# Zero-filling of the two-row bias operand on GpSimd, in a raw-Bass GNN, GRU and layer-norm kernel with hand-written semaphores

A Trainium2 kernel in raw Bass, reviewed for correctness before it was run.

## The reference

~~~python
import numpy as np
import jax
import jax.numpy as jnp
def _softmax(x, axis=-1):
    return jax.nn.softmax(x, axis=axis)
def _gelu(x):
    return jax.nn.gelu(x, approximate=True)
def _silu(x):
    return jax.nn.silu(x)
def _sigmoid(x):
    return jax.nn.sigmoid(x)
def _layernorm(x, axis=-1, eps=1e-05):
    m = jnp.mean(x, axis=axis, keepdims=True)
    v = jnp.var(x, axis=axis, keepdims=True)
    return (x - m) / jnp.sqrt(v + eps)
def _scatter_add(tgt, idx, src, axis=0):
    return tgt.at[idx].add(src)
def _segment_sum(src, seg, n):
    return jax.ops.segment_sum(src, seg, n)
kernel_name = 'mk_adj_resnorm_d1_adj_r2_345b56'
def setup_inputs(seed: int=0):
    np.random.seed(seed)
    _w = jnp.asarray
    def _rec_inputs():
        import jax
        import jax.numpy as jnp
        _gk = jax.random.key(seed)
        x = -0.003407 + 1.001 * jax.random.normal(jax.random.fold_in(_gk, 1), (512, 128), jnp.float32)
        _a = jax.random.bernoulli(jax.random.fold_in(_gk, 2), 0.0078125, (512, 512))
        adj = _a.astype(jnp.int32)
        return (x, adj)
    x, adj = _rec_inputs()
    def _L0_gnn_setup():
        import jax, jax.numpy as jnp
        import numpy as np
        N = 512
        H = 128
        key = jax.random.key(seed)
        k1, k2, k3, k4, k5, k6, k7 = jax.random.split(key, 7)
        s = 1.0 / np.sqrt(H)
        node_features = jax.random.normal(k1, (N, H), dtype=jnp.float32)
        adjacency_matrix = jax.random.randint(k2, (N, N), 0, 2, dtype=jnp.int32)
        edge_table = jax.random.normal(k3, (N * N, H), dtype=jnp.float32)
        w_ih = jax.random.uniform(k4, (3 * H, H), minval=-s, maxval=s, dtype=jnp.float32)
        w_hh = jax.random.uniform(k5, (3 * H, H), minval=-s, maxval=s, dtype=jnp.float32)
        b_ih = jax.random.uniform(k6, (3 * H,), minval=-s, maxval=s, dtype=jnp.float32)
        b_hh = jax.random.uniform(k7, (3 * H,), minval=-s, maxval=s, dtype=jnp.float32)
        return {'node_features': node_features, 'adjacency_matrix': adjacency_matrix, 'edge_table': edge_table, 'w_ih': w_ih, 'w_hh': w_hh, 'b_ih': b_ih, 'b_hh': b_hh}
    _L0_gnn_all = _L0_gnn_setup()
    _L0_gnn_in = {k: v for k, v in _L0_gnn_all.items() if k in ('edge_table', 'w_ih', 'w_hh', 'b_ih', 'b_hh')}
    del _L0_gnn_all
    return {'x': x, 'adj': adj, 'L0_gnn_edge_table': _L0_gnn_in['edge_table'], 'L0_gnn_w_ih': _L0_gnn_in['w_ih'], 'L0_gnn_w_hh': _L0_gnn_in['w_hh'], 'L0_gnn_b_ih': _L0_gnn_in['b_ih'], 'L0_gnn_b_hh': _L0_gnn_in['b_hh']}
def reference(x, adj, L0_gnn_edge_table, L0_gnn_w_ih, L0_gnn_w_hh, L0_gnn_b_ih, L0_gnn_b_hh):
    import jax
    import jax.numpy as jnp
    def _L0_gnn_ref(node_features, adjacency_matrix, edge_table, w_ih, w_hh, b_ih, b_hh):
        import jax, jax.numpy as jnp
        import numpy as np
        N = 512
        H = 128
        n, h = node_features.shape
        T = edge_table.reshape(n, n, h)
        adj = adjacency_matrix.astype(node_features.dtype)
        agg = jnp.einsum('ij,jh,ijh->ih', adj, node_features, T)
        gi = agg @ w_ih.T + b_ih
        gh = node_features @ w_hh.T + b_hh
        ir, iz, in_ = jnp.split(gi, 3, axis=-1)
        hr, hz, hn = jnp.split(gh, 3, axis=-1)
        r = jax.nn.sigmoid(ir + hr)
        z = jax.nn.sigmoid(iz + hz)
        nn_ = jnp.tanh(in_ + r * hn)
        return (1.0 - z) * nn_ + z * node_features
    x = _layernorm(x + _L0_gnn_ref(x, adj, L0_gnn_edge_table, L0_gnn_w_ih, L0_gnn_w_hh, L0_gnn_b_ih, L0_gnn_b_hh), axis=-1)
    return x
_drawn_inputs = setup_inputs
def setup_inputs(seed=0):
    import zlib
    import numpy as np
    out = dict(_drawn_inputs(seed))
    spreads = {}
    factors = {'L0_gnn_b_ih': 3.521, 'L0_gnn_b_hh': 5.343}
    for name, (base, spread) in spreads.items():
        noise = np.random.default_rng([zlib.crc32(name.encode()), seed]).standard_normal(out[name].shape)
        drawn = base * np.exp(spread * noise) if base else spread * noise
        out[name] = jnp.asarray(drawn.astype(out[name].dtype))
    for name, factor in factors.items():
        out[name] = (out[name] * factor).astype(out[name].dtype)
    return out
~~~

## The kernel before

This version deadlocked:

~~~text
DeadlockException: Deadlock detected!
simulate(): machine quiescent with 41 timeline(s) still parked — deadlock:
  core 0 I-170: parked on SemWait { wait: SyncWait { sync_type: semaphore, id: 125, ant_name: Some("direct_indexed"), wait_mode: sem_ge_imm, wait_value: Some(2), wait_reg: None }, receive_overhead_ns: 8 }
  core 0 I-248: parked on SemWait { wait: SyncWait { sync_type: semaphore, id: 115, ant_name: Some("bias_zeroed"), wait_mode: sem_ge_imm, wait_value: Some(1), wait_reg: None }, receive_overhead_ns: 4 }
  core 0 I-398: parked on DeviceAcquire { device: Engine { engine: PE, component: WAIT_STAGE }, role: OTHER, parts: DeviceParts { mask: 65535, mode: 0 } }
  core 0 I-398: parked on SemWait { wait: SyncWait { sync_type: semaphore, id: 120, ant_name: Some("adj16_made"), wait_mode: sem_ge_imm, wait_value: Some(2), wait_reg: None }, receive_overhead_ns: 29 }
  core 0 I-399: parked on DeviceAcquire { device: Engine { engine: PE, component: WAIT_STAGE }, role: OTHER, parts: DeviceParts { mask: 65535, mode: 0 } }
  core 0 I-400: parked on DeviceAcquire { device: Engine { engine: PE, component: WAIT_STAGE }, role: OTHER, parts: DeviceParts { mask: 65535, mode: 0 } }
  core 0 I-401: parked on DeviceAcquire { device: Engine { engine: PE, component: WAIT_STAGE }, role: OTHER, parts: DeviceParts { mask: 65535, mode: 0 } }
  core 0 I-403: parked on DeviceAcquire { device: Engine { engine: PE, component: WAIT_STAGE }, role: OTHER, parts: DeviceParts { mask: 65535, mode: 0 } }
[cut]
~~~

~~~python
from contextlib import ExitStack
import concourse.bass as bass
from concourse import mybir
F32 = mybir.dt.float32
F32R = mybir.dt.float32r
F16 = mybir.dt.float16
I32 = mybir.dt.int32
ALU = mybir.AluOpType
ACT = mybir.ActivationFunctionType
AX = mybir.AxisListType
P = 128
TOP = 8
SLOTS = 2 * TOP
EDGE = 1024.0
DIRECT = 3
REST = SLOTS - DIRECT
WINDOWS = ((0, 2), (0, 4), (1, 5), (3, 7))
CHUNKS = WINDOWS[-1][1]
CHUNKS_PER_BANK = 3
BANK = 512
ROWS_PER_LOAD = 4
BUFFERS = 2
ACT_TARGETS = 10
EPS = 1e-5
def gnn_gru_norm(nc, x, x_t, adj_t, edge_table, w_ih_t, w_hh_t, b_ih, b_hh, out):
    N, H = x.shape
    NT = N // P
    G3 = 3 * H
    INVALID = N * N
    GATHERS = NT * DIRECT + CHUNKS
    XR = H + REST + 2
    COL_LIST, COL_BASE, COL_J = H, H + REST, H + REST + 1
    STRIDE = BANK // CHUNKS_PER_BANK
    BANKS = -(-CHUNKS // CHUNKS_PER_BANK)
    groups = [range(b * CHUNKS_PER_BANK, min((b + 1) * CHUNKS_PER_BANK, CHUNKS)) for b in range(BANKS)]
    BAD = 3 * NT + 1
    LOADS = N // ROWS_PER_LOAD
    with ExitStack() as ctx:
        def sb(name, shape, dt=F32):
            return ctx.enter_context(nc.sbuf_tensor(name, shape, dt))
        def psum(name, shape):
            return ctx.enter_context(nc.psum_tensor(name, shape, F32))
        def sem(name):
            return ctx.enter_context(nc.semaphore(name))
        adj_sb = sb("adj_sb", [P, NT, N], I32)
        x_sb = sb("x_sb", [P, NT, H])
        xT_sb = sb("xT_sb", [P, N])
        wih_sb = sb("wih_sb", [P, G3])
        whh_sb = sb("whh_sb", [P, G3])
        bias2 = sb("bias2", [2, BANK])
        ones2 = sb("ones2", [2, P])
        key_of_i = sb("key_of_i", [P, N])
        row_first = sb("row_first", [1, N], F16)
        row_last = sb("row_last", [1, N], F16)
        ones16 = sb("ones16", [1, P], F16)
        edge_diag = sb("edge_diag", [P, P], F16)
        minus_edge = sb("minus_edge", [1, 1])
        edge_n_1 = sb("edge_n_1", [1, 1])
        rank_odd = sb("rank_odd", [P, CHUNKS * P])
        rank_of = sb("rank_of", [P, CHUNKS])
        slot_iota = sb("slot_iota", [P, REST])
        flat_of_j = sb("flat_of_j", [P, NT])
        before = sb("before", [P, P])
        ones = sb("ones", [P, P])
        low = sb("low", [P, NT])
        high = sb("high", [P, NT])
        adj16 = sb("adj16", [P, NT, N], F16)
        keys0 = sb("keys0", [P, N])
        lists = sb("lists", [P, NT, SLOTS])
        last = sb("last", [P, NT, TOP])
        last_key = sb("last_key", [P, NT, TOP])
        is_new = sb("is_new", [P, NT, TOP])
        filled = sb("filled", [P, NT, SLOTS])
        idx_direct = sb("idx_direct", [P, NT, DIRECT], I32)
        rest_n = sb("rest_n", [P, NT])
        rest_end = sb("rest_end", [P, NT])
        x_rest = sb("x_rest", [P, NT, XR])
        base = sb("base", [P, NT])
        minus_mid = sb("minus_mid", [P, NT])
        half_sq = sb("half_sq", [P, NT])
        off_sq = sb("off_sq", [P, NT, 4 * P])
        rank_hot = sb("rank_hot", [P, NT, 4 * P])
        slot_of = sb("slot_of", [P, CHUNKS])
        flat_of_c = sb("flat_of_c", [P, CHUNKS])
        slot_key = sb("slot_key", [P, CHUNKS, REST])
        rest_key = sb("rest_key", [P, CHUNKS])
        idx_rest = sb("idx_rest", [P, CHUNKS], I32)
        edge = sb("edge", [P, GATHERS, H])
        prod = sb("prod", [P, GATHERS, H])
        high_part = sb("high_part", [P, NT * DIRECT, H], F32R)
        low_part = sb("low_part", [P, NT * DIRECT, H], F32R)
        off_i = sb("off_i", [P, 2, N])
        direct_hot = sb("direct_hot", [P, NT * DIRECT, N], F32R)
        rest_hot = sb("rest_hot", [P, CHUNKS, N])
        aggT = sb("aggT", [P, N])
        adj_sum = sb("adj_sum", [P, NT])
        adj_off = sb("adj_off", [P, 1])
        found = sb("found", [P, NT])
        scratch = sb("scratch", [P, NT * N])
        bad = sb("bad", [P, BAD])
        bad_n = sb("bad_n", [1, 1], I32)
        rz = sb("rz", [P, NT, 2 * H])
        rh = sb("rh", [P, NT, H])
        pre_n = sb("pre_n", [P, NT, H])
        n_gate = sb("n_gate", [P, NT, H])
        zx = sb("zx", [P, NT, H])
        x_part = sb("x_part", [P, NT, H])
        n_part = sb("n_part", [P, NT, H])
        y = sb("y", [P, NT, H])
        stats = sb("stats", [P, NT, 6])
        mv = sb("mv", [P, NT, 2])
        rstd = sb("rstd", [P, NT])
        shift = sb("shift", [P, NT])
        out_sb = sb("out_sb", [P, NT, H])
        warm = sb("warm", [P, 2])
        credit = sb("credit", [P, 2 * BUFFERS])
        half = sb("half", [P, 1])
        eps = sb("eps", [P, 1])
        std = sb("std", [P, NT])
        adj_f = sb("adj_f", [P, NT, N])
        table = sb("table", [P, BUFFERS, ROWS_PER_LOAD, NT * H])
        agg_ps = psum("agg_ps", [P, BANK])
        gru_ps = psum("gru_ps", [P, NT, BANK])
        rest_ps = psum("rest_ps", [P, BANKS, BANK])
        base_ps = rest_ps[:, BANKS - 1, BANK - 32:BANK - 32 + NT]
        bad_ps = rest_ps[0:1, 0, 0:BAD]
        first_ps = [None] + [gru_ps[:, t, :] for t in range(1, NT)]
        last_ps = [agg_ps[:]] + [rest_ps[:, t, :] for t in range(NT - 1)]
        assert len(groups[-1]) * STRIDE <= BANK - 32 and XR <= STRIDE
        assert BANKS >= BUFFERS + 1
        def chunk_ps(q, a, b):
            o = (q % CHUNKS_PER_BANK) * STRIDE
            return rest_ps[:, q // CHUNKS_PER_BANK, o + a:o + b]
        def group_ps(g, a, b):
            n = len(groups[g])
            return rest_ps[:, g, 0:n * STRIDE].rearrange("p (q c) -> p q c", q=n)[:, :, a:b]
        adj_loaded = [sem(f"adj_loaded{t}") for t in range(NT)]
        x_loaded, xT_loaded, w_loaded, bias_loaded = sem("x_loaded"), sem("xT_loaded"), sem("w_loaded"), sem("bias_loaded")
        key_of_i_ready, index_consts, rank_consts, edge_diag_ready, rows_ready = (
            sem("key_of_i_ready"), sem("index_consts"), sem("rank_consts"), sem("edge_diag_ready"), sem("rows_ready"))
        ones_ready, before_ready, bias_zeroed, ones2_ready, edge_zeroed = (
            sem("ones_ready"), sem("before_ready"), sem("bias_zeroed"), sem("ones2_ready"), sem("edge_zeroed"))
        scalars_ready, warm_ready, adj16_made, keys0_made, keys_summed = (
            sem("scalars_ready"), sem("warm_ready"), sem("adj16_made"), sem("keys0_made"), sem("keys_summed"))
        first_made, last_made, direct_indexed, last_key_made, is_new_made = (
            sem("first_made"), sem("last_made"), sem("direct_indexed"), sem("last_key_made"), sem("is_new_made"))
        lists_made, filled_made, rest_counted, found_counted, listed = (
            sem("lists_made"), sem("filled_made"), sem("rest_counted"), sem("found_counted"), sem("listed"))
        bases_summed, base_made, mid_made, half_sq_made, off_sq_made = (
            sem("bases_summed"), sem("base_made"), sem("mid_made"), sem("half_sq_made"), sem("off_sq_made"))
        x_rest_ready, rank_hot_made, group_compacted, slot_made, slot_key_made = (
            sem("x_rest_ready"), sem("rank_hot_made"), sem("group_compacted"), sem("slot_made"), sem("slot_key_made"))
        rest_indexed, prod_made, high_made, low_made, off_i_made = (
            sem("rest_indexed"), sem("prod_made"), sem("high_made"), sem("low_made"), sem("off_i_made"))
        direct_hot_act, direct_hot_dve, rest_hot_made, adj_off_made, bad_made = (
            sem("direct_hot_act"), sem("direct_hot_dve"), sem("rest_hot_made"), sem("adj_off_made"), sem("bad_made"))
        bad_counted, guard_ready, rest_end_made, agg_summed, aggT_ready = (
            sem("bad_counted"), sem("guard_ready"), sem("rest_end_made"), sem("agg_summed"), sem("aggT_ready"))
        gates_summed, rz_made, rh_made, pre_n_made, n_made = (
            sem("gates_summed"), sem("rz_made"), sem("rh_made"), sem("pre_n_made"), sem("n_made"))
        zx_made, x_part_made, n_part_made, y_made, stats_made = (
            sem("zx_made"), sem("x_part_made"), sem("n_part_made"), sem("y_made"), sem("stats_made"))
        mv_made, rstd_made, std_made, shift_made, out_made = (
            sem("mv_made"), sem("rstd_made"), sem("std_made"), sem("shift_made"), sem("out_made"))
        out_made_act, stored = (
            sem("out_made_act"), sem("stored"))
        gathered = [sem(f"gathered{g}") for g in range(GATHERS)]
        adj_f_made = sem("adj_f_made")
        table_loaded = [sem(f"table_loaded{b}") for b in range(BUFFERS)]
        table_free = [sem(f"table_free{b}") for b in range(BUFFERS)]
        weighted = [sem(f"weighted{b}") for b in range(BUFFERS)]
        rows_summed = [sem(f"rows_summed{b}") for b in range(BUFFERS)]
        rows_free = [sem(f"rows_free{b}") for b in range(BUFFERS)]
        out_rows = out.rearrange("(t p) h -> p t h", p=P)
        table_rows = edge_table.rearrange("(l r t p) h -> l r p t h", r=ROWS_PER_LOAD, t=NT, p=P)
        HALF = NT // 2
        block = ctx.enter_context(nc.Block())
        @block.sync
        def _(sp):
            for t in range(NT):
                sp.dma_start(adj_sb[:, t, :], adj_t[t * P:(t + 1) * P, :]).then_inc(adj_loaded[t], 16)
            sp.dma_start(xT_sb[:], x_t).then_inc(xT_loaded, 16)
            sp.dma_start(whh_sb[:], w_hh_t).then_inc(w_loaded, 16)
            sp.dma_start(x_sb[:], x.rearrange("(t p) h -> p t h", p=P)).then_inc(x_loaded, 16)
            sp.dma_start(wih_sb[:], w_ih_t).then_inc(w_loaded, 16)
            sp.wait_ge(guard_ready, 1)
            broken = sp.value_load(bad_n[0:1, 0:1], min_val=0, max_val=P)
            with sp.If(broken != 0):
                with sp.Fori(0, LOADS // BUFFERS) as step:
                    for b in range(BUFFERS):
                        sp.wait_ge(table_free[b], step + 1)
                        for r in range(ROWS_PER_LOAD):
                            src = table_rows[bass.ds(step * BUFFERS + b, 1), r, :, :, :].rearrange("l p t h -> (l p) t h")
                            sp.dma_start(table[:, b, r, :].rearrange("p (t h) -> p t h", t=NT), src).then_inc(table_loaded[b], 16)
            sp.wait_ge(out_made, HALF)
            sp.dma_start(out_rows[:, 0:HALF, :], out_sb[:, 0:HALF, :]).then_inc(stored, 16)
            sp.wait_ge(stored, 32)
        @block.gpsimd
        def _(pool):
            nc.gpsimd.iota(key_of_i[:], [[-1, N]], base=N + int(EDGE), channel_multiplier=0,
                           allow_small_or_imprecise_dtypes=True).then_inc(key_of_i_ready, 1)
            nc.gpsimd.memset(ones16[:], 1.0).then_inc(ones_ready, 1)
            nc.gpsimd.memset(ones[:], 1.0).then_inc(ones_ready, 1)
            nc.gpsimd.memset(edge_diag[:], 0.0).then_inc(ones_ready, 1)
            nc.gpsimd.memset(ones2[:], 1.0).then_inc(ones2_ready, 1)
            pool.wait_ge(ones_ready, 3)
            nc.gpsimd.affine_select(out=edge_diag[:], in_=edge_diag[:], compare_op=ALU.not_equal, fill=EDGE, base=0,
                                    pattern=[[1, P]], channel_multiplier=-1).then_inc(edge_diag_ready, 1)
            nc.gpsimd.iota(flat_of_j[:], [[P, NT]], base=INVALID + int(EDGE) * N, channel_multiplier=1,
                           allow_small_or_imprecise_dtypes=True).then_inc(index_consts, 1)
            nc.gpsimd.affine_select(out=before[:], in_=ones[:], compare_op=ALU.is_gt, fill=0.0, base=0,
                                    pattern=[[1, P]], channel_multiplier=-1).then_inc(before_ready, 1)
            nc.gpsimd.iota(rank_odd[:], [[2, CHUNKS * P]], base=1, channel_multiplier=0,
                           allow_small_or_imprecise_dtypes=True).then_inc(rank_consts, 1)
            nc.gpsimd.iota(rank_of[:], [[P, CHUNKS]], base=0, channel_multiplier=1,
                           allow_small_or_imprecise_dtypes=True).then_inc(rank_consts, 1)
            nc.gpsimd.iota(slot_iota[:], [[1, REST]], base=0, channel_multiplier=0,
                           allow_small_or_imprecise_dtypes=True).then_inc(rank_consts, 1)
            nc.gpsimd.iota(x_rest[:, :, COL_J], [[P, NT]], base=0, channel_multiplier=1,
                           allow_small_or_imprecise_dtypes=True).then_inc(x_rest_ready, 1)
            for t in range(NT):
                nc.gpsimd.memset(low[:, t:t + 1], float(WINDOWS[t][0] * P)).then_inc(rank_consts, 1)
                nc.gpsimd.memset(high[:, t:t + 1], float(WINDOWS[t][1] * P)).then_inc(rank_consts, 1)
            pool.wait_ge(edge_zeroed, 1)
            for t in range(NT):
                pool.wait_ge(direct_indexed, t + 1)
                for s in range(DIRECT):
                    g = t * DIRECT + s
                    nc.gpsimd.indirect_dma_start(
                        out=edge[:, g, :], out_offset=None, in_=edge_table,
                        in_offset=bass.IndirectOffsetOnAxis(ap=idx_direct[:, t, s:s + 1], axis=0),
                        bounds_check=N * N - 1, oob_is_err=False).then_inc(gathered[g], 16)
            for b, qs in enumerate(groups):
                pool.wait_ge(rest_indexed, b + 1)
                for q in qs:
                    g = NT * DIRECT + q
                    nc.gpsimd.indirect_dma_start(
                        out=edge[:, g, :], out_offset=None, in_=edge_table,
                        in_offset=bass.IndirectOffsetOnAxis(ap=idx_rest[:, q:q + 1], axis=0),
                        bounds_check=N * N - 1, oob_is_err=False).then_inc(gathered[g], 16)
            for t in range(NT):
                pool.wait_ge(rz_made, t + 1)
                nc.gpsimd.tensor_tensor(zx[:, t, :], rz[:, t, H:2 * H], x_sb[:, t, :], ALU.mult).then_inc(zx_made, 1)
                pool.wait_ge(zx_made, t + 1)
                nc.gpsimd.tensor_tensor(x_part[:, t, :], zx[:, t, :], x_sb[:, t, :], ALU.add).then_inc(x_part_made, 1)
        @block.scalar
        def _(act):
            act.wait_ge(scalars_ready, 4)
            nc.scalar.activation(warm[:, 0:1], half[:], ACT.Sigmoid).then_inc(warm_ready, 1)
            act.wait_ge(key_of_i_ready, 1)
            nc.scalar.activation(row_last[:], key_of_i[0:1, :], ACT.Identity, scale=-1.0, bias=edge_n_1[:]).then_inc(rows_ready, 1)
            nc.scalar.activation(row_first[:], key_of_i[0:1, :], ACT.Identity, bias=minus_edge[:]).then_inc(rows_ready, 1)
            for t in range(NT):
                act.wait_ge(adj_loaded[t], 16)
                nc.scalar.activation(adj16[:, t, :], adj_sb[:, t, :], ACT.Identity, accum_out=adj_sum[:, t:t + 1]).then_inc(adj16_made, 1)
                if t == 0:
                    act.wait_ge(bias_zeroed, 1)
                    act.dma_start(bias2[0:1, 0:G3], b_ih.rearrange("(a g) -> a g", a=1)).then_inc(bias_loaded, 16)
                    act.dma_start(bias2[1:2, 0:2 * H], b_hh[0:2 * H].rearrange("(a g) -> a g", a=1)).then_inc(bias_loaded, 16)
                    act.dma_start(bias2[1:2, G3:G3 + H], b_hh[2 * H:G3].rearrange("(a g) -> a g", a=1)).then_inc(bias_loaded, 16)
            def direct_target(g):
                t, s = divmod(g, DIRECT)
                act.wait_ge(direct_indexed, t + 1)
                nc.scalar.activation(off_i[:, g % 2, :], key_of_i[:], ACT.Abs, scale=-1.0, bias=lists[:, t, s:s + 1]).then_inc(off_i_made, 1)
                act.wait_ge(off_i_made, g + 1)
                nc.scalar.activation(direct_hot[:, g, :], off_i[:, g % 2, :], ACT.Relu, scale=-1.0, bias=ones[:, 0:1]).then_inc(direct_hot_act, 1)
            def high(t):
                gs = slice(t * DIRECT, (t + 1) * DIRECT)
                act.wait_ge(prod_made, t + 1)
                nc.scalar.copy(high_part[:, gs, :], prod[:, gs, :]).then_inc(high_made, 1)
            for g in range(4):
                direct_target(g)
            act.wait_ge(x_loaded, 16)
            nc.scalar.copy(x_rest[:, :, 0:H], x_sb[:]).then_inc(x_rest_ready, 1)
            act.wait_ge(mid_made, 1)
            act.wait_ge(rank_consts, 3 + 2 * NT)
            for t, (a, b) in enumerate(WINDOWS):
                nc.scalar.activation(off_sq[:, t, 0:(b - a) * P], rank_odd[:, a * P:b * P], ACT.Square, scale=0.5,
                                     bias=minus_mid[:, t:t + 1]).then_inc(off_sq_made, 1)
            high(0)
            for g in range(4, 6):
                direct_target(g)
            high(1)
            for g in range(6, 9):
                direct_target(g)
            high(2)
            for g in range(9, ACT_TARGETS):
                direct_target(g)
            high(3)
            nc.scalar.activation(scratch[:], adj_sb[:].rearrange("p t i -> p (t i)"), ACT.Square, bias=half[:],
                                 accum_out=adj_off[:]).then_inc(adj_off_made, 1)
            act.wait_ge(guard_ready, 1)
            broken = act.value_load(bad_n[0:1, 0:1], min_val=0, max_val=P)
            act.wait_ge(agg_summed, 1)
            with act.If(broken == 0):
                for t in range(NT):
                    nc.scalar.copy(aggT[:, t * P:(t + 1) * P], agg_ps[:, t * P:(t + 1) * P]).then_inc(aggT_ready, 1)
            with act.Else():
                with act.Fori(0, LOADS // BUFFERS) as step:
                    for b in range(BUFFERS):
                        act.wait_ge(rows_summed[b], step + 1)
                        nc.scalar.copy(aggT[:, bass.ds((step * BUFFERS + b) * ROWS_PER_LOAD, ROWS_PER_LOAD)],
                                       rest_ps[:, b, 0:ROWS_PER_LOAD]).then_inc(rows_free[b], 1)
                for b in range(BUFFERS):
                    act.wait_ge(rows_free[b], LOADS // BUFFERS + 1)
                nc.scalar.copy(warm[:, 1:2], half[:]).then_inc(aggT_ready, NT)
            def gates(t):
                act.wait_ge(gates_summed, t + 1)
                nc.scalar.activation(rz[:, t, :], gru_ps[:, t, 0:2 * H], ACT.Sigmoid).then_inc(rz_made, 1)
            def new(t):
                act.wait_ge(pre_n_made, t + 1)
                nc.scalar.activation(n_gate[:, t, :], pre_n[:, t, :], ACT.Tanh).then_inc(n_made, 1)
            gates(0)
            for t in range(1, NT):
                gates(t)
                new(t - 1)
            new(NT - 1)
            nc.scalar.activation(warm[:, 0:1], eps[:], ACT.Sqrt).then_inc(warm_ready, 1)
            act.wait_ge(mv_made, NT)
            nc.scalar.activation(std[:], mv[:, :, 1], ACT.Sqrt, bias=eps[:]).then_inc(std_made, 1)
            act.wait_ge(shift_made, 1)
            for t in range(HALF, NT):
                nc.scalar.activation(out_sb[:, t, :], y[:, t, :], ACT.Identity, scale=rstd[:, t:t + 1],
                                     bias=shift[:, t:t + 1]).then_inc(out_made_act, 1)
            act.wait_ge(out_made_act, NT - HALF)
            act.dma_start(out_rows[:, HALF:NT, :], out_sb[:, HALF:NT, :]).then_inc(stored, 16)
        @block.tensor
        def _(pe):
            def keys(t):
                pe.wait_ge(adj16_made, t + 1)
                for row, bank in ((row_last, last_ps[t]), (row_first, first_ps[t])):
                    if bank is not None:
                        nc.tensor.matmul(bank, edge_diag[:], adj16[:, t, :], start=True, stop=False)
                        nc.tensor.matmul(bank, ones16[:], row[:], start=False, stop=True).then_inc(keys_summed, 1)
            def gh(t):
                if t >= 1:
                    pe.wait_ge(first_made, t + 1)
                nc.tensor.matmul(gru_ps[:, t, :], ones2[:], bias2[:], start=True, stop=False, skip_group_check=True)
                lhs = xT_sb[:, t * P:(t + 1) * P]
                nc.tensor.matmul(gru_ps[:, t, 0:2 * H], lhs, whh_sb[:, 0:2 * H], start=False, stop=False, skip_group_check=True)
                nc.tensor.matmul(gru_ps[:, t, G3:G3 + H], lhs, whh_sb[:, 2 * H:G3], start=False, stop=False, skip_group_check=True)
            pe.wait_ge(ones_ready, 1)
            pe.wait_ge(rows_ready, 2)
            pe.wait_ge(edge_diag_ready, 1)
            for t in range(NT):
                if t >= 1:
                    pass
                keys(t)
            pe.wait_ge(ones2_ready, 1)
            pe.wait_ge(bias_loaded, 48)
            pe.wait_ge(xT_loaded, 16)
            pe.wait_ge(w_loaded, 32)
            gh(0)
            gh(1)
            pe.wait_ge(before_ready, 1)
            pe.wait_ge(rest_counted, 1)
            nc.tensor.matmul(base_ps, before[:], rest_n[:], start=True, stop=False, skip_group_check=True)
            for k in range(1, NT):
                mm = nc.tensor.matmul(base_ps[:, k:NT], ones[:], rest_n[:, 0:NT - k], start=False, stop=(k == NT - 1), skip_group_check=True)
            mm.then_inc(bases_summed, 1)
            gh(2)
            gh(3)
            pe.wait_ge(x_rest_ready, 4)
            for b, qs in enumerate(groups):
                for q in qs:
                    tiles = [t for t in range(NT) if WINDOWS[t][0] <= q < WINDOWS[t][1]]
                    pe.wait_ge(rank_hot_made, tiles[-1] + 1)
                    for t in tiles:
                        o = (q - WINDOWS[t][0]) * P
                        mm = nc.tensor.matmul(chunk_ps(q, 0, XR), rank_hot[:, t, o:o + P], x_rest[:, t, :],
                                              start=(t == tiles[0]), stop=(t == tiles[-1]))
                mm.then_inc(group_compacted, 1)
            for t in range(NT):
                pe.wait_ge(low_made, t + 1)
                pe.wait_ge(high_made, t + 1)
                for g in range(t * DIRECT, (t + 1) * DIRECT):
                    if g < ACT_TARGETS:
                        pe.wait_ge(direct_hot_act, g + 1)
                    else:
                        pe.wait_ge(direct_hot_dve, g + 1 - ACT_TARGETS)
                    nc.tensor.matmul(agg_ps[:], high_part[:, g, :], direct_hot[:, g, :], start=(g == 0), stop=False)
                    nc.tensor.matmul(agg_ps[:], low_part[:, g, :], direct_hot[:, g, :], start=False, stop=False)
            for q in range(CHUNKS):
                if q == CHUNKS - 2:
                    pe.wait_ge(prod_made, NT + CHUNKS_PER_BANK)
                    pe.wait_ge(bad_made, 4)
                    nc.tensor.matmul(bad_ps, ones[:, 0:1], bad[:], start=True, stop=True).then_inc(bad_counted, 1)
                pe.wait_ge(rest_hot_made, q + 1)
                pe.wait_ge(prod_made, NT + q + 1)
                mm = nc.tensor.matmul(agg_ps[:], prod[:, NT * DIRECT + q, :], rest_hot[:, q, :],
                                      start=False, stop=(q == CHUNKS - 1))
            mm.then_inc(agg_summed, 1)
            pe.wait_ge(guard_ready, 1)
            broken = pe.value_load(bad_n[0:1, 0:1], min_val=0, max_val=P)
            with pe.If(broken != 0):
                pe.wait_ge(adj_f_made, 1)
                with pe.Fori(0, LOADS // BUFFERS) as step:
                    for b in range(BUFFERS):
                        pe.wait_ge(weighted[b], step + 1)
                        pe.wait_ge(rows_free[b], step + 1)
                        for r in range(ROWS_PER_LOAD):
                            for t in range(NT):
                                i = (step * BUFFERS + b) * ROWS_PER_LOAD + r
                                mm = nc.tensor.matmul(rest_ps[:, b, r:r + 1], table[:, b, r, t * H:(t + 1) * H],
                                                      adj_f[:, t, bass.ds(i, 1)], start=(t == 0), stop=(t == NT - 1))
                        mm.then_inc(rows_summed[b], 1)
                        nc.tensor.matmul(rest_ps[0:1, BUFFERS, 0:1], ones[:, 0:1], ones[:, 0:1], start=True, stop=True).then_inc(table_free[b], 1)
            for t in range(NT):
                pe.wait_ge(aggT_ready, t + 1)
                nc.tensor.matmul(gru_ps[:, t, 0:G3], aggT[:, t * P:(t + 1) * P], wih_sb[:], start=False, stop=True,
                                 skip_group_check=True).then_inc(gates_summed, 1)
        @block.vector
        def _(dve):
            for value, at in ((-0.5, half), (EPS, eps), (-EDGE, minus_edge), (EDGE + N + 1, edge_n_1)):
                nc.vector.memset(at[:], value).then_inc(scalars_ready, 1)
            nc.vector.memset(edge[:], 0.0).then_inc(edge_zeroed, 1)
            n_keys = [0, 0]
            def first(t):
                if t == 0:
                    dve.wait_ge(adj_loaded[0], 16)
                    nc.vector.tensor_tensor(keys0[:], adj_sb[:, 0, :], key_of_i[:], ALU.mult).then_inc(keys0_made, 1)
                    dve.wait_ge(keys0_made, 1)
                    nc.vector.max(lists[:, 0, 0:TOP], keys0[:]).then_inc(first_made, 1)
                else:
                    dve.wait_ge(keys_summed, 2 * t + 1)
                    nc.vector.max(lists[:, t, 0:TOP], first_ps[t]).then_inc(first_made, 1)
            def last_ones(t):
                dve.wait_ge(keys_summed, max(2 * t, 1))
                nc.vector.max(last[:, t, :], last_ps[t]).then_inc(last_made, 1)
            def index(t):
                dve.wait_ge(first_made, t + 1)
                nc.vector.tensor_scalar(idx_direct[:, t, :], lists[:, t, 0:DIRECT], float(-N), flat_of_j[:, t:t + 1],
                                        ALU.mult, ALU.add).then_inc(direct_indexed, 1)
            dve.wait_ge(key_of_i_ready, 1)
            first(0)
            dve.wait_ge(index_consts, 1)
            index(0)
            for t in range(1, NT):
                first(t)
                last_ones(t - 1)
                index(t)
            last_ones(NT - 1)
            dve.wait_ge(last_made, NT)
            nc.vector.tensor_scalar(last_key[:], last[:], -1.0, 2 * EDGE + N + 1, ALU.mult, ALU.add).then_inc(last_key_made, 1)
            dve.wait_ge(last_key_made, 1)
            nc.vector.tensor_tensor(is_new[:], last_key[:], lists[:, :, TOP - 1:TOP].to_broadcast([P, NT, TOP]),
                                    ALU.is_lt).then_inc(is_new_made, 1)
            dve.wait_ge(is_new_made, 1)
            nc.vector.tensor_tensor(lists[:, :, TOP:SLOTS], last_key[:], is_new[:], ALU.mult).then_inc(lists_made, 1)
            dve.wait_ge(lists_made, 1)
            nc.vector.tensor_scalar(filled[:], lists[:], EDGE, None, ALU.is_gt).then_inc(filled_made, 1)
            nc.vector.tensor_copy(x_rest[:, :, COL_LIST:COL_LIST + REST], lists[:, :, DIRECT:SLOTS]).then_inc(x_rest_ready, 1)
            dve.wait_ge(filled_made, 1)
            nc.vector.tensor_reduce(rest_n[:], filled[:, :, DIRECT:SLOTS], AX.X, ALU.add).then_inc(rest_counted, 1)
            nc.vector.tensor_reduce(found[:], filled[:], AX.X, ALU.add).then_inc(found_counted, 1)
            dve.wait_ge(rest_counted, 1)
            nc.vector.scalar_tensor_tensor(out=half_sq[:], in0=rest_n[:], scalar=0.25, in1=rest_n[:],
                                           op0=ALU.mult, op1=ALU.mult).then_inc(half_sq_made, 1)
            dve.wait_ge(bases_summed, 1)
            nc.vector.scalar_tensor_tensor(out=minus_mid[:], in0=rest_n[:], scalar=-0.5, in1=base_ps,
                                           op0=ALU.mult, op1=ALU.subtract).then_inc(mid_made, 1)
            nc.vector.tensor_copy(x_rest[:, :, COL_BASE], base_ps).then_inc(x_rest_ready, 1)
            nc.vector.tensor_copy(base[:], base_ps).then_inc(base_made, 1)
            dve.wait_ge(base_made, 1)
            nc.vector.tensor_tensor(rest_end[:], base[:], rest_n[:], ALU.add).then_inc(rest_end_made, 1)
            def rank(t):
                w = (WINDOWS[t][1] - WINDOWS[t][0]) * P
                dve.wait_ge(off_sq_made, t + 1)
                nc.vector.tensor_scalar(rank_hot[:, t, 0:w], off_sq[:, t, 0:w], half_sq[:, t:t + 1], None,
                                        ALU.is_lt).then_inc(rank_hot_made, 1)
            def product(t):
                gs = slice(t * DIRECT, (t + 1) * DIRECT)
                for g in range(t * DIRECT, (t + 1) * DIRECT):
                    dve.wait_ge(gathered[g], 16)
                nc.vector.tensor_tensor(prod[:, gs, :], edge[:, gs, :], x_sb[:, t:t + 1, :].to_broadcast([P, DIRECT, H]),
                                        ALU.mult).then_inc(prod_made, 1)
            def low_of(t):
                gs = slice(t * DIRECT, (t + 1) * DIRECT)
                dve.wait_ge(high_made, t + 1)
                nc.vector.tensor_tensor(low_part[:, gs, :], prod[:, gs, :], high_part[:, gs, :], ALU.subtract).then_inc(low_made, 1)
            def rest_index(b):
                qs = slice(groups[b][0], groups[b][-1] + 1)
                dve.wait_ge(group_compacted, b + 1)
                nc.vector.tensor_tensor(slot_of[:, qs], rank_of[:, qs],
                                        group_ps(b, COL_BASE, COL_BASE + 1).rearrange("p q c -> p (q c)"), ALU.subtract).then_inc(slot_made, 1)
                nc.vector.tensor_scalar(flat_of_c[:, qs], group_ps(b, COL_J, COL_J + 1).rearrange("p q c -> p (q c)"),
                                        INVALID + EDGE * N, None, ALU.add).then_inc(slot_made, 1)
                dve.wait_ge(slot_made, 2 * b + 2)
                for q in groups[b]:
                    nc.vector.scalar_tensor_tensor(out=slot_key[:, q, :], in0=slot_iota[:], scalar=slot_of[:, q:q + 1],
                                                   in1=chunk_ps(q, COL_LIST, COL_LIST + REST), op0=ALU.is_equal, op1=ALU.mult,
                                                   accum_out=rest_key[:, q:q + 1]).then_inc(slot_key_made, 1)
                dve.wait_ge(slot_key_made, groups[b][-1] + 1)
                nc.vector.scalar_tensor_tensor(out=idx_rest[:, qs], in0=rest_key[:, qs], scalar=float(-N), in1=flat_of_c[:, qs],
                                               op0=ALU.mult, op1=ALU.add).then_inc(rest_indexed, 1)
            def rest_target(q):
                nc.vector.tensor_scalar(rest_hot[:, q, :], key_of_i[:], rest_key[:, q:q + 1], None, ALU.is_equal).then_inc(rest_hot_made, 1)
            dve.wait_ge(x_loaded, 16)
            rank(0)
            rank(1)
            rank(2)
            rank(3)
            product(0)
            rest_index(0)
            low_of(0)
            rest_index(1)
            rest_index(2)
            dve.wait_ge(found_counted, 1)
            dve.wait_ge(adj16_made, NT)
            dve.wait_ge(rest_end_made, 1)
            nc.vector.tensor_tensor(bad[:, 0:NT], base[:], low[:], ALU.is_lt).then_inc(bad_made, 1)
            nc.vector.tensor_tensor(bad[:, NT:2 * NT], rest_end[:], high[:], ALU.is_gt).then_inc(bad_made, 1)
            nc.vector.tensor_tensor(bad[:, 2 * NT:3 * NT], adj_sum[:], found[:], ALU.not_equal).then_inc(bad_made, 1)
            product(1)
            rest_target(0)
            low_of(1)
            product(2)
            rest_target(1)
            low_of(2)
            rest_target(2)
            for g in range(ACT_TARGETS, NT * DIRECT):
                t, s = divmod(g, DIRECT)
                nc.vector.tensor_scalar(direct_hot[:, g, :], key_of_i[:], lists[:, t, s:s + 1], None, ALU.is_equal).then_inc(direct_hot_dve, 1)
            product(3)
            rest_target(3)
            low_of(3)
            for q in range(CHUNKS):
                if q + 4 < CHUNKS:
                    rest_target(q + 4)
                g = NT * DIRECT + q
                dve.wait_ge(gathered[g], 16)
                nc.vector.tensor_tensor(prod[:, g, :], edge[:, g, :], chunk_ps(q, 0, H), ALU.mult).then_inc(prod_made, 1)
                if q == 1:
                    dve.wait_ge(adj_off_made, 1)
                    nc.vector.tensor_scalar(bad[:, 3 * NT:BAD], adj_off[:], N * NT / 4, None, ALU.not_equal).then_inc(bad_made, 1)
                if q == CHUNKS - 2:
                    dve.wait_ge(bad_counted, 1)
                    nc.vector.tensor_reduce(bad_n[:], bad_ps, AX.X, ALU.max).then_inc(guard_ready, 1)
            dve.wait_ge(guard_ready, 1)
            broken = dve.value_load(bad_n[0:1, 0:1], min_val=0, max_val=P)
            with dve.If(broken != 0):
                nc.vector.tensor_copy(adj_f[:], adj_sb[:]).then_inc(adj_f_made, 1)
                for b in range(BUFFERS):
                    nc.vector.memset(credit[:, 2 * b:2 * b + 1], 0.0).then_inc(table_free[b], 1)
                    nc.vector.memset(credit[:, 2 * b + 1:2 * b + 2], 0.0).then_inc(rows_free[b], 1)
                with dve.Fori(0, LOADS // BUFFERS) as step:
                    for b in range(BUFFERS):
                        dve.wait_ge(table_loaded[b], (step + 1) * (16 * ROWS_PER_LOAD))
                        nc.vector.tensor_tensor(table[:, b], table[:, b],
                                                x_sb[:].rearrange("p t h -> p (t h)").unsqueeze(1).to_broadcast([P, ROWS_PER_LOAD, NT * H]),
                                                ALU.mult).then_inc(weighted[b], 1)
            def reset_n(t):
                dve.wait_ge(rz_made, t + 1)
                nc.vector.tensor_tensor(rh[:, t, :], rz[:, t, 0:H], gru_ps[:, t, G3:G3 + H], ALU.mult).then_inc(rh_made, 1)
            def pre(t):
                dve.wait_ge(rh_made, t + 1)
                nc.vector.tensor_tensor(pre_n[:, t, :], rh[:, t, :], gru_ps[:, t, 2 * H:G3], ALU.add).then_inc(pre_n_made, 1)
            def n_of(t):
                dve.wait_ge(n_made, t + 1)
                nc.vector.scalar_tensor_tensor(out=n_part[:, t, :], in0=rz[:, t, H:2 * H], scalar=-1.0, in1=n_gate[:, t, :],
                                               op0=ALU.add, op1=ALU.mult).then_inc(n_part_made, 1)
            def total(t):
                dve.wait_ge(n_part_made, t + 1)
                dve.wait_ge(x_part_made, t + 1)
                nc.vector.tensor_tensor(y[:, t, :], x_part[:, t, :], n_part[:, t, :], ALU.subtract).then_inc(y_made, 1)
            def moments(t):
                dve.wait_ge(y_made, t + 1)
                nc.vector.bn_stats(stats[:, t, :], y[:, t, :]).then_inc(stats_made, 1)
            def aggregate(t):
                dve.wait_ge(stats_made, t + 1)
                nc.vector.bn_aggr(mv[:, t, :], stats[:, t, :]).then_inc(mv_made, 1)
            for t in range(NT + 1):
                if t < NT:
                    reset_n(t)
                if t >= 2:
                    moments(t - 2)
                if t < NT:
                    pre(t)
                if t >= 2:
                    aggregate(t - 2)
                if t >= 1:
                    n_of(t - 1)
                    total(t - 1)
            moments(NT - 1)
            aggregate(NT - 1)
            dve.wait_ge(std_made, 1)
            nc.vector.reciprocal(rstd[:], std[:]).then_inc(rstd_made, 1)
            dve.wait_ge(rstd_made, 1)
            nc.vector.scalar_tensor_tensor(out=shift[:], in0=mv[:, :, 0], scalar=-1.0, in1=rstd[:],
                                           op0=ALU.mult, op1=ALU.mult).then_inc(shift_made, 1)
            for t in range(HALF):
                nc.vector.tensor_scalar(out_sb[:, t, :], y[:, t, :], mv[:, t, 0:1], rstd[:, t:t + 1],
                                        ALU.subtract, ALU.mult).then_inc(out_made, 1)
def kernel(x, adj, L0_gnn_edge_table, L0_gnn_w_ih, L0_gnn_w_hh, L0_gnn_b_ih, L0_gnn_b_hh):
    import numpy as np
    import concourse.bacc as bacc
    from concourse.bass_utils import run_bass_kernel_spmd
    x, adj, w_ih, w_hh = (np.asarray(a) for a in (x, adj, L0_gnn_w_ih, L0_gnn_w_hh))
    arrays = {
        "x": np.ascontiguousarray(x),
        "x_t": np.ascontiguousarray(x.T),
        "adj_t": np.ascontiguousarray(adj.T),
        "edge_table": np.ascontiguousarray(L0_gnn_edge_table),
        "w_ih_t": np.ascontiguousarray(w_ih.T),
        "w_hh_t": np.ascontiguousarray(w_hh.T),
        "b_ih": np.ascontiguousarray(L0_gnn_b_ih),
        "b_hh": np.ascontiguousarray(L0_gnn_b_hh),
    }
    nc = bacc.Bacc("TRN2", target_bir_lowering=False, num_devices=1)
    args = [nc.dram_tensor(name, a.shape, mybir.dt.from_np(a.dtype), kind="ExternalInput").ap()
            for name, a in arrays.items()]
    out = nc.dram_tensor("out", x.shape, F32, kind="ExternalOutput").ap()
    gnn_gru_norm(nc, *args, out)
    r = run_bass_kernel_spmd(nc, [arrays], core_ids=[0])
    return r.results[0]["out"]
~~~

## The change

The kernel lists the edges of each source node, gathers only those edge-table rows, sums them per target with one-hot matmuls, and finishes with a GRU cell and a layer norm. Both GRU bias vectors enter PSUM through one two-row matmul against `bias2`, whose unused columns must be zero. The change has GpSimd clear `bias2` and signal `bias_zeroed`. ScalarE waits for that signal before it issues the three bias loads.

~~~diff
--- before.py
+++ after.py
@@ -202,8 +202,9 @@
             nc.gpsimd.memset(ones16[:], 1.0).then_inc(ones_ready, 1)
             nc.gpsimd.memset(ones[:], 1.0).then_inc(ones_ready, 1)
             nc.gpsimd.memset(edge_diag[:], 0.0).then_inc(ones_ready, 1)
             nc.gpsimd.memset(ones2[:], 1.0).then_inc(ones2_ready, 1)
+            nc.gpsimd.memset(bias2[:], 0.0).then_inc(bias_zeroed, 1)
             pool.wait_ge(ones_ready, 3)
             nc.gpsimd.affine_select(out=edge_diag[:], in_=edge_diag[:], compare_op=ALU.not_equal, fill=EDGE, base=0,
                                     pattern=[[1, P]], channel_multiplier=-1).then_inc(edge_diag_ready, 1)
             nc.gpsimd.iota(flat_of_j[:], [[P, NT]], base=INVALID + int(EDGE) * N, channel_multiplier=1,
~~~

## The check

The check is the build for the chip, then a run in the instruction-level simulator with its race detector on. The run must end, and the outputs must be finite and agree with the reference within bounds. The ways it can end:

A. it passes
B. a data race: two accesses to the same memory (SBUF, PSUM or DRAM) that nothing orders, a PSUM bank conflict among them
C. a semaphore race: a wait that different increments can meet, or an increment or clear that is not ordered with a wait and can change what the wait sees
D. deadlock or hang: instructions wait on each other for ever, whether the build finds the cycle, the simulator stops, or the run times out
E. NaN or inf turns up in an output or on the way
F. wrong values: finite, but they differ from the reference by more than the check allows
G. a read of memory that was never written or still holds another tile's data, or an access out of bounds
H. the build refuses the kernel: no space, an operand or instruction that the hardware rules do not allow, or a check of the builder such as low-precision accumulation
I. the chip stops the program with an error

## The review, before the run

**Earlier stop.** ScalarE parked at `act.wait_ge(bias_zeroed, 1)`, which nothing incremented. PE then starved on `adj16_made` ≥ 2 and GpSimd on `direct_indexed` ≥ 2. The added memset has no wait ahead of it on GpSimd, so ScalarE is released.

**`bias2`.** GpSimd writes both rows. The three DMAs are issued after ScalarE's wait, and PE reads after `pe.wait_ge(bias_loaded, 48)`, which is 3 × 16. Row 0 columns 384–511 and row 1 columns 256–383 stay zero, so nothing is read unwritten. Input bias fills 0–383; hidden bias fills 0–255 and 384–511, matching the `gru_ps` layout.

**Counts past the old stop.**
- `keys_summed` is 1 after tile 0. Tile t gives its last-keys at 2t and first-keys at 2t+1, as the waits `max(2 * t, 1)` and `2 * t + 1` assume.
- `rank_consts`: 3 iotas and 8 memsets make 11 = `3 + 2 * NT`.
- `x_rest_ready`: GpSimd 1, ScalarE 1, DVE 2, total 4.
- `bad_made`: 3, plus 1 at q = 1, total 4.
- `slot_made` is 2 per group; `slot_key_made` reaches 3, 6, 7.
- `stored` is 32.

Outside the dense fallback, waits on sums fed by several engines or DMAs ask for the full total.

**Cycles.** At q = 5 DVE waits for `bad_counted`. PE by then needs `prod_made` up to 9 (chunk 4) and `bad_made` 4, both already issued by DVE. `adj_off_made` follows `high(3)`, which needs only `product(3)`. `low_of` and `high` alternate without a loop.

**PSUM, 1 + 4 + 3 = 8 banks.**
- `agg_ps` and `rest_ps` first hold last-keys. Their reuse follows `dve.wait_ge(last_made, NT)`, through `rest_counted` or later signals.
- `gru_ps` 1–3 hold first-keys; `gh` waits for `first_made` ≥ t+1.
- `base_ps` shares bank 2 with chunk 6. That chunk needs `rank_hot_made` 4, after DVE's `base_made` wait, so all three base reads have finished.
- `bad_ps` overwrites bank 0 only after `prod_made` ≥ 7, when chunks 0–2 have been read.
- The bias matmul's `start=True` sets the bits of all 512 columns, so later GRU matmuls accumulate. The Trainium skill's page on PSUM says `first_mm` clears bits over the bank, not data; finished chunks therefore survive the next chunk's start.
- In the gates, DVE touches a bank only after `rz_made`, when ScalarE's read is over.

**Least trusted: ordering taken through other signals.** Nothing waits on `half_sq_made`, yet `rank` reads `half_sq` as a pointer scalar. DVE first waits for `base_made`, signalled by a later DVE instruction. `off_sq_made` also descends from the later `mid_made`. In-order completion closes this. ScalarE's `ones[:, 0:1]` bias is covered by `direct_indexed`, back through `index_consts` to GpSimd's `ones_ready` wait. GpSimd's `x_sb` read is covered by `rz_made`, after ScalarE's `x_loaded` wait. `off_i` is reused by one in-order engine, with waits between.

**Indices and numerics.** A key is 1536 − i, so the index is 786432 + j − 512·key = 512i + j. Unfilled keys are at most 512, giving at least 524288, outside the bound. Those rows keep the zeros ordered by `edge_zeroed`. Everything is exact below 2^24. Mean degree 4 leaves about 1.35 rest edges per node, about 172 per tile: ends near 172, 345, 518 and 690 fit the windows ending at 256, 512, 640 and 896, and starts fit too. Sixteen slots cover any likely degree, so the dense fallback should not run. The direct products are split into high and low F32R parts, and the rest edges' products use fp32. `x_part - n_part` equals x + zx + (1−z)n.

**Space and build.** SBUF comes to roughly 183 KiB per partition, and the old version already built. The new instruction is an ordinary SBUF memset starting at partition 0. All 143 columns of `x_rest` are written.

Chances: A 0.87, B 0.04, C 0.02, D 0.02, E 0.01, F 0.02, G 0.01, H 0.01, I 0.00.

Forecast: A.

## The result

The version passed the check.

## Why

**The earlier stop.** In the old code ScalarE reaches `act.wait_ge(bias_zeroed, 1)` inside its adjacency loop, on the trip `t == 0`, right after the first `adj16_made` increment. No line anywhere incremented `bias_zeroed`, so the waiter had no holder. The dump shows it: I-248 parked on `bias_zeroed` with value 1.

The other two semaphore waits shown follow. `adj16_made` at 2 is `keys(1)`, since the wait is `t + 1`, and ScalarE never reaches its second conversion. Without `keys(1)`, DVE's `keys_summed` wait of 3 in `first(1)` cannot pass, so `direct_indexed` never reaches 2, where GpSimd is parked.

**The new increment.** `nc.gpsimd.memset(bias2[:], 0.0).then_inc(bias_zeroed, 1)` stands before GpSimd's first wait, so it depends on no other engine. One increment meets one wait for 1. Moved below the trip of the gather loop that waits for `direct_indexed` at 2, it would close a cycle: GpSimd needs DVE, DVE needs PE, PE needs ScalarE, and ScalarE needs the memset. That variant was not run.

**`bias2`.** The memset writes both rows. ScalarE issues the three bias DMAs after its wait, and PE reads after `pe.wait_ge(bias_loaded, 48)`, which is 3 × 16. Without ScalarE's wait, zeros and DMA data would hit the same bytes unordered. Clearing nothing would leave row 0 columns 384–511 and row 1 columns 256–383 unwritten, and the matmul against `bias2[:]` reads all 512 columns. The variant without ScalarE's wait was not run.

**Waits beyond the old stop.** The full totals match their producers:
- `rank_consts` gets 3 iotas and 8 memsets, against `3 + 2 * NT` = 11.
- `x_rest_ready` gets 1 from GpSimd, 1 from ScalarE and 2 from DVE, against 4.
- `bad_made` gets 3 and then 1, against 4.
- `stored` gets two stores of 16, against 32.

At `q == CHUNKS - 2`, which is q = 5, DVE waits for `bad_counted`. PE's path there needs `prod_made` 9 and `bad_made` 4, both issued earlier by DVE. Placing DVE's last `bad_made` line after that wait would have closed a cycle.

**Shared PSUM banks.** `base_ps` lies in bank 2, which chunk 6 reuses. PE waits for `rank_hot_made` 4 first, and DVE issues those instructions after `dve.wait_ge(base_made, 1)`, behind all three reads of `base_ps`. `bad_ps` overwrites bank 0 only after `pe.wait_ge(prod_made, NT + CHUNKS_PER_BANK)`, when chunks 0 to 2 have been multiplied.

**Numbers.** A key is 1536 − i, so the gather index is 512·i + j. An unfilled key is at most 512 and gives an index of at least 524288, past `bounds_check=N * N - 1`. Those rows keep the zeros ordered by `edge_zeroed`.

**Not settled.** The pass covers the run with its inputs. By the expected degree the dense branch is not taken, but no output shown says so, and its loops may be unexercised. Nothing shown gives the size of the numeric error.

## On a chip

By the Trainium skill's page on ScalarE, activations are table splines with per-function error budgets, loosest for `Sqrt`, so the accuracy of the sigmoid, tanh and square root on silicon stays open. The code also lets `rank` read `half_sq` through a wait on a later DVE instruction's semaphore, and nothing shown runs that on a chip.

## The review in hindsight

The forecast was right. The deciding step was matching the earlier dump to `act.wait_ge(bias_zeroed, 1)`, seeing that nothing incremented that semaphore, and noting that the new memset "has no wait ahead of it on GpSimd". The review then counted on past the old stop, where the earlier run had proved nothing, and closed the `bad_counted` handshake and the reuse of banks 0 and 2 with lines of code.

Two small weaknesses did not affect the result. The space figure of "roughly 183 KiB" is nearer 184 thousand bytes, about 180 KiB. "In-order completion closes this" for `half_sq` was asserted; the firm part is that DVE waits on `base_made` from an instruction issued later on the same engine, and the run passed with the race detector on.

## What to carry to other kernels

When a fix supplies a missing increment, check three things: that the new producer has nothing ahead of it that depends on the waiter, that the count meets the wait, and that the guarded buffer is ordered through to its last reader. Then count every wait after the old stop afresh, because a run that parked there proves nothing about the code behind it. For each PSUM bank that is reused, name the wait that places its last reader before the next write.
